# A change to a kernel

A Trainium2 kernel in raw Bass. Each change is traced through the code before it is run; then its result is given, and at the end why.

## The inputs

From the reference program:

~~~python
kernel_name = 'mk_gnn_ffn_d1_gnn_r8_6fe119'
~~~

The reference program's inputs, by name, type and shape:

~~~text
x: float32 [6250, 256]
src: int32 [200000]
dst: int32 [200000]
edge_attr_2: float32 [200000, 2]
L0_gnn_W_forward: float32 [64, 256]
L0_gnn_W_reverse: float32 [64, 256]
L0_gnn_attn_forward: float32 [1, 4, 64]
L0_ffn_gate_w: float32 [256, 16]
L0_ffn_gate_b: float32 [16]
L0_ffn_w1: float32 [16, 256, 512]
L0_ffn_b1: float32 [16, 512]
L0_ffn_w2: float32 [16, 512, 256]
L0_ffn_b2: float32 [16, 256]
L0_ffn_gamma: float32 [256]
L0_ffn_beta: float32 [256]
~~~

## The kernel

This version passes the check below. Parts that the changes do not touch are left out, as marked.

~~~python
from contextlib import ExitStack
import concourse.bass as bass
from concourse import mybir
F32 = mybir.dt.float32
BF16 = mybir.dt.bfloat16
I32 = mybir.dt.int32
U32 = mybir.dt.uint32
ALU = mybir.AluOpType
ACT = mybir.ActivationFunctionType
AX = mybir.AxisListType
ds = bass.ds
P = 128
N = 6250
D = 256
HD = 64
HEADS = 4
NT = -(-N // P)
NP = NT * P
LAST = N - (NT - 1) * P
U = 7
NG = NT // U
assert NG * U == NT and NG % 2 == 1
EDGES = 200000
K = 8
# ... lines 25 to 29 left out
W = 16
# ... lines 31 to 36 left out
MAXWIN = NP // W
# ... lines 38 to 42 left out
E = 16
F = 512
KC = D // P
FC = F // P
R5 = 4
LEAST = -(-2 * N // P // R5)
assert LEAST >= 6 and NT == 2 * (LEAST - 4) + NT % (LEAST - 4)
NJ = (2 * N + E * (P - 1)) // P + 1
NJ += -NJ % R5
CAP = -(-(N + P) // P) * P
# ... lines 53 to 59 stand in the diff
def after(eng, sem, count):
    if isinstance(count, int) and count <= 0:
        return
    eng.wait_ge(sem, count)
def settle(eng, turns):
    eng.sem_inc(turns, 1)
# ... lines 66 to 70 left out
def groups(eng, step):
    step(0)
    with eng.Fori(1, NG - 1) as i:
        step(i)
    step(NG - 1)
def alternate(eng, step):
    step(0, 0, 0)
    step(1, 1, 0)
    with eng.Fori(1, NG // 2) as k:
        for v in range(2):
            step(k * 2 + v, v, k)
    step(NG - 1, 0, NG // 2)
def build(nc, x, src, dst, attr, w_fwd, w_rev, w_fwd_t, w_rev_t, attn_t, gate_w, gate_b,
# ... lines 84 to 90 stand in the diff
                return ctx.enter_context(nc.sbuf_tensor(name, shape, dt))
            def ps(name, shape, dt=F32):
                return ctx.enter_context(nc.psum_tensor(name, shape, dt))
            def sem(name):
                return ctx.enter_context(nc.semaphore(name))
            return sb, ps, sem
        sb, _, sem = tensors(whole)
# ... lines 98 to 107 left out
        pad_row = sb("pad_row", [P, XROW])
        sent = [sem("rows_sent0"), sem("rows_sent1")]
        shared = sb("shared", [P, max(HEADS * (NP + W), E * FC * D)])
        w2_sb = shared[:, 0:E * FC * D].rearrange("p (e c d) -> p e c d", e=E, c=FC)
        w2_loaded = sem("second_weights_loaded")
        with ExitStack() as graph:
            gsb, _, _ = tensors(graph)
            acc = shared[0:MSG, 0:HEADS * (NP + W)].rearrange("p (h n) -> p h n", h=HEADS)
# ... lines 116 to 120 left out
def stage_edges(nc, tensors, g):
# ... lines 122 to 124 left out
    with ExitStack() as edges:
# ... lines 126 to 130 left out
        before = esb("before", [1, NCH], I32)
# ... lines 132 to 136 left out
        def gather(pool, s):
            for k in range(K):
                pool.indirect_dma_start(out=rows[:, s, k, :], out_offset=None, in_=table,
                                        in_offset=bass.IndirectOffsetOnAxis(ap=index[:, s, k:k + 1], axis=0))\
                    .then_inc(gathered[s], 16)
        with ExitStack() as ctx:
            sb, ps, sem = tensors(ctx)
# ... lines 144 to 150 left out
            xn = sb("xn", [P, U, D])
            lohi = xn[:, :, :].rearrange("p u d -> p (u d)")[:, 0:2 * NU].rearrange("p (m n) -> p m n", m=2)
# ... lines 153 to 164 left out
            p_xt = ps("p_xt", [P, 2, 512])
# ... lines 166 to 175 left out
            turns = sem("dve_turns")
# ... lines 177 to 193 left out
            s_first = sem("first_row")
# ... lines 195 to 203 left out
            with nc.Block() as block:
# ... lines 205 to 221 left out
                def _(pool):
                    pool.memset(ident[:, :], 0.0).then_inc(s_init, 1)
                    pool.wait_ge(s_init, 1)
                    pool.affine_select(out=ident[:, :], in_=ident[:, :], compare_op=ALU.not_equal, fill=1.0,
                                       base=0, pattern=[[-1, P]], channel_multiplier=1).then_inc(s_ident, 1)
                    pool.memset(ones[:, :], 1.0).then_inc(s_ident, 1)
                    pool.iota(iota_w[:, :], pattern=[[1, W]], base=0, channel_multiplier=0,
                              allow_small_or_imprecise_dtypes=True).then_inc(s_ident, 1)
                    pool.memset(acc[:, :, :], 0.0)
                    for v in range(2):
                        pool.wait_ge(s_stored[v], 16 * ((NG + 1 - v) // 2))
                    pool.wait_ge(s_max, NG)
# ... lines 234 to 237 left out
                def _(act):
                    def copy(t, u):
                        act.wait_ge(s_xt, t + 1)
                        after(act, s_tab, t - reuse(u, 2, U) + 1)
                        act.activation(xn_t[:, u % 2, :, :], p_xt[:, u % 2, 0:D].rearrange("p (c n) -> p c n", c=KC),
                                       ACT.Copy).then_inc(s_xtc, 1)
                    def table_copy(t, u, i, v, k):
# ... lines 245 to 248 left out
                        act.activation(tab[:, v, u, :], p_tab[:, u % 2, 0:ROW], ACT.Copy).then_inc(s_tabc, 1)
# ... lines 250 to 254 left out
                    def step(i, v, k):
                        for u in range(U):
                            copy(i * U + u, u)
                            if u:
                                table_copy(i * U + u - 1, u - 1, i, v, k)
                            if u == U - 3 and not (isinstance(i, int) and i == NG - 1):
                                act.wait_ge(s_xn, (i + 1) * U)
                                deviation(i + 1)
                        table_copy(i * U + U - 1, U - 1, i, v, k)
                        act.wait_ge(s_tabc, (i + 1) * U)
                        act.dma_start(tv[i] if isinstance(i, int) else
                                      tv[ds(i, 1)].rearrange("g p u c -> (g p) u c"), tab[:, v, :, :])\
                           .then_inc(s_stored[v], 16)
# ... lines 268 to 270 left out
                def _(pe):
# ... lines 272 to 294 left out
                    def step(i):
                        for u in range(U):
                            transpose(i * U + u, u)
                            if u:
                                product(i * U + u - 1, u - 1)
                        product(i * U + U - 1, U - 1)
# ... lines 301 to 319 left out
                    pe.wait_ge(s_first, 2)
# ... lines 321 to 332 left out
                def _(dve):
# ... lines 334 to 348 left out
                    base = done[0]
                    def step(i, v, k):
                        n = base + 2 * i
                        dve.wait_ge(s_x, 16 * (i + 1))
                        for u in range(U):
                            last = dve.bn_stats(stats[:, u, :], token_rows[:, ds(i * U + u, 1), 0:D]
                                                .rearrange("p a d -> p (a d)"))
                        last.then_inc(s_chain, 1)
                        dve.wait_ge(s_chain, n + 1)
                        settle(dve, turns)
                        for u in range(U):
                            last = dve.bn_aggr(mv[:, u, :], stats[:, u, :])
                        last.then_inc(s_mv, 1)
                        dve.wait_ge(s_rstd, i + 1)
                        dve.reciprocal(rstd[:, :], rstd[:, :]).then_inc(s_chain, 1)
                        dve.wait_ge(s_chain, n + 2)
                        for u in range(U):
                            after(dve, s_xt, (i - 1) * U + u + 1)
                            dve.tensor_scalar(xn[:, u, :], token_rows[:, ds(i * U + u, 1), 0:D]
                                              .rearrange("p a d -> p (a d)"),
                                              mv[:, u, 0:1], rstd[:, u:u + 1], ALU.subtract, ALU.mult)\
                               .then_inc(s_xn, 1)
                        if not (isinstance(i, int) and i == 0):
                            largest(i - 1, 1 - v)
# ... lines 373 to 390 left out
                    dve.wait_ge(s_max, NG)
# ... lines 392 to 402 left out
                    for m, of in enumerate((p_xt, p_tab)):
                        dve.tensor_copy(row[m][:, 0:4 * UB], of[0:1, 0, 0:4 * UB])
                        dve.tensor_copy(row[m][:, 4 * UB:NU], of[0:1, 1, 0:3 * UB]).then_inc(s_first, 1)
                    dve.wait_ge(s_first, 2)
                    by_chunk = [row[m].rearrange("p (c u) -> p c u", u=UPC) for m in range(3)]
                    base, most, widest, count, until = (chunk[:, m, :] for m in range(5))
# ... lines 409 to 447 left out
        with ExitStack() as ctx:
            sb, ps, sem = tensors(ctx)
# ... lines 450 to 470 left out
            turns = sem("pool_turns")
# ... lines 472 to 488 left out
            def chunks(eng, begin, step, begun=0):
                loaded = begin(0)
                for s in range(begun, RING):
                    step(s, s, 0, loaded)
                with eng.Fori(1, NIT) as it:
                    loaded = begin(it)
# ... lines 495 to 507 left out
            with nc.Block() as block:
                @block.sync
                def _(sp):
                    def step(c, s, it, _):
                        after(sp, gathered[s], 16 * K * it)
                        sp.dma_start(index[:, s, :], src[c] if isinstance(c, int)
                                     else src[ds(c, 1)].rearrange("a p k -> (a p) k")).then_inc(index_ready[s], 16)
# ... lines 515 to 517 left out
                    def step(c, s, it, _):
                        pool.wait_ge(index_ready[s], 16 * (it + 1))
                        after(pool, rows_used, c - RING + 1)
                        after(pool, rev_part, c - RING + 1)
                        settle(pool, turns)
                        gather(pool, s)
                    chunks(pool, lambda it: None, step, EARLY)
                @block.scalar
                def _(act):
                    def step(c, s, it, _):
                        v = s % 2
                        after(act, rows_used, c)
                        act.activation(attr_p, attr_all[:, :, ds(c * K, K)], ACT.Copy)\
                           .then_inc(attr_ready, 1)
                        act.wait_ge(gathered[s], 16 * K * (it + 1))
                        after(act, msg_ready, c - 1)
                        for k in range(K):
                            last = act.activation(p_part[:, v, k, :], rows[:, s, k, COLS:COLS + HD], ACT.Copy,
                                                  scale=attr_all[:, 1, ds(c * K + k, 1)])
                        last.then_inc(rev_part, 1)
                        act.wait_ge(score_ready, c + 1)
                        after(act, val_ready, c)
                        act.activation(ex_p, score[:, v, :, :], ACT.Exp, bias=neg_shift[:, 0:1])\
                           .then_inc(exp_ready, 1)
# ... lines 542 to 546 left out
                    def step(c, s, it, loaded):
                        v = s % 2
                        pe.wait_ge(msg_ready, c + 1)
                        pe.wait_ge(val_ready, c + 1)
                        after(pe, added, UPC * (c - 1))
                        sum_units(pe, p_win[:, v, :], v, hot_ex[:, v, :, :, :], UPC).then_inc(summed, 1)
                        with pe.If(loaded[s] > EXTRA - 1):
                            ahead, = load(pe, before[:, ds(c, 1)], NCH * (MAXWIN + 1))
                            with pe.Fori(0, loaded[s] >> 13) as j:
                                pe.wait_ge(x_hot, ahead + j + 1)
                                sum_units(pe, p_x[:, :], v, hot_ex_x[:, :, :, :], 1).then_inc(x_summed, 1)
                            pe.nop()
                    chunks(pe, begin, step)
                @block.vector
                def _(dve):
# ... lines 562 to 565 left out
                    def add_window(psum, node):
                        to = acc[:, :, ds(node, W)]
                        return dve.tensor_tensor(to, to, psum.rearrange("p (h w) -> p h w", h=HEADS), ALU.add)
                    def step(c, s, it, loaded):
# ... lines 570 to 579 left out
                        if isinstance(c, int) and c == 0:
                            dve.wait_ge(s_iota, 1)
                        after(dve, val_ready, c)
                        dve.tensor_tensor(hot[:, :, :],
                                          dst_rel[:, ds(c * K, K)].unsqueeze(2).broadcast_to([P, K, W]),
# ... lines 585 to 588 left out
                        dve.tensor_tensor(raw[:, :, :], part[:, :, HD:COLS], rev_p, ALU.add).then_inc(raw_ready, 1)
                        dve.wait_ge(raw_ready, c + 1)
                        dve.scalar_tensor_tensor(out=score[:, v, :, :], in0=raw[:, :, :], scalar=0.2, in1=raw[:, :, :],
                                                 op0=ALU.mult, op1=ALU.max).then_inc(score_ready, 1)
                        if not isinstance(c, int) or c > 0:
# ... lines 594 to 600 left out
                        dve.tensor_tensor(msg[:, v, :, 0:HD], part[:, :, 0:HD], p_part[:, v, :, :], ALU.add)\
# ... lines 602 to 604 left out
                        dve.tensor_tensor(
                            hot_ex[:, v, :, :, :],
                            hot[:, :, :].unsqueeze(2).broadcast_to([P, K, HEADS, W]),
                            ex_p.unsqueeze(3).broadcast_to([P, K, HEADS, W]), ALU.mult)\
                           .then_inc(val_ready, 1)
                        extra_windows(c, s, loaded[s])
                    def finish(c, s):
                        words = load(dve, firsts[:, ds(c * UPC, UPC)], NP - 1)
# ... lines 613 to 617 left out
                    def extra_windows(c, s, word):
                        with dve.If(word > EXTRA - 1):
                            ahead, = load(dve, before[:, ds(c, 1)], NCH * (MAXWIN + 1))
                            here = dst_rel[:, ds(c * K, K)]
                            dve.tensor_scalar(rel_x[:, :], here, float(W), FAR, ALU.is_lt, ALU.mult)
                            dve.tensor_copy(iota_x[:, :], iota_w[:, :])
                            dve.drain()
                            dve.tensor_tensor(rel_x[:, :], rel_x[:, :], here, ALU.add)
                            dve.drain()
                            dve.tensor_tensor(rel_x[:, :].rearrange("p (u k) -> p u k", u=UPC),
                                              rel_x[:, :].rearrange("p (u k) -> p u k", u=UPC),
                                              behind[:, ds(c * UPC, UPC)].unsqueeze(2).broadcast_to([P, UPC, KU]),
                                              ALU.add)
                            dve.drain()
                            with dve.Fori(0, word >> 13) as j:
# ... lines 633 to 636 left out
                                dve.tensor_tensor(
                                    hot_ex_x[:, :, :, :],
                                    hot_x[:, :, :].unsqueeze(2).broadcast_to([P, K, HEADS, W]),
                                    ex_p.unsqueeze(3).broadcast_to([P, K, HEADS, W]), ALU.mult)\
                                   .then_inc(x_hot, 1)
                                dve.tensor_scalar(iota_x[:, :], iota_x[:, :], float(W), None, ALU.add)
                                dve.wait_ge(x_summed, ahead + j + 1)
                                node = nc.s_assert_within(first_of(word) + j * W, 0, NP - 1)
# ... lines 645 to 648 left out
                    dve.tensor_copy(iota_p, iota_w[:, :]).then_inc(s_iota, 1)
                    chunks(dve, begin, step)
                    finish(NCH - 1, RING - 1)
def stage_nodes(nc, tensors, g):
# ... lines 653 to 658 stand in the diff
    GB = 4
    GROUPS = [(0, GB), (GB, U)]
    with ExitStack() as ctx:
        sb, ps, sem = tensors(ctx)
# ... lines 663 to 676 left out
        xn = sb("xn3", [P, 2, U, XROW])
# ... lines 678 to 706 left out
        p_g = ps("p_g", [P, GB, 512])
        p_t = ps("p_t", [P, 2, 512])
        p_l = ps("p_l", [P, 512])
        p_n = ps("p_n", [P, 2, 256])
# ... lines 711 to 728 left out
        s_nm = sem("normalised3")
# ... lines 730 to 739 left out
        s_slot = sem("slot_steps")
        s_ready = sem("slots_ready")
        s_c = sem("constants3")
# ... lines 743 to 748 stand in the diff
            return isinstance(i, int) and i == NG - 1
        def first(i):
            return isinstance(i, int) and i == 0
        with nc.Block() as block:
            @block.sync
# ... lines 754 to 759 stand in the diff
                    rows = nc.values_load_multi_w_load_instructions(
                        run_end[:, e:e + 4], engines=[sp.engine], min_val=0, max_val=SLOTS - P)[1]
                    for row in rows:
# ... lines 763 to 768 stand in the diff
                pool.memset(pad_expert[:, :], float(E)).then_inc(s_c2, 1)
# ... lines 770 to 776 stand in the diff
                                          (region, E, CAP, 0), (token, U, P, 1)):
                    pool.iota(tile[:, :], pattern=[[by, n]], base=0, channel_multiplier=rows,
                              allow_small_or_imprecise_dtypes=True).then_inc(s_c, 1)
                pool.iota(total[:, :, 0], pattern=[[CAP, E]], base=0, channel_multiplier=0,
                          allow_small_or_imprecise_dtypes=True).then_inc(s_c, 1)
                pool.wait_ge(s_c2, 4)
                pool.affine_select(out=earlier[:, :], in_=earlier[:, :], compare_op=ALU.is_gt, fill=0.0,
                                   base=0, pattern=[[1, P]], channel_multiplier=-1).then_inc(s_c, 1)
                for pad in (pad_expert, pad_far):
                    pool.affine_select(out=pad[:, :], in_=pad[:, :], compare_op=ALU.is_ge, fill=0.0,
                                       base=-LAST, pattern=[[0, 1]], channel_multiplier=1).then_inc(s_c, 1)
                pool.memset(restart[:, :, 0:1], 0.0).then_inc(s_c, 1)
                def step(i, v, k):
                    if not first(i):
                        dispatch(i - 1, 1 - v)
                def dispatch(i, v):
                    pool.wait_ge(s_nm, (i + 1) * U)
                    pool.wait_ge(s_ready, i + 1)
                    settle(pool, pool_turns)
                    for n in range(G):
                        pool.indirect_dma_start(
                            out=dispatched, out_offset=bass.IndirectOffsetOnAxis(ap=slot_i[:, v, n:n + 1], axis=0),
                            in_=xn[:, v, n // 2, :], in_offset=None, bounds_check=SLOTS - 1, oob_is_err=False)\
                            .then_inc(sent[v], 16)
                alternate(pool, step)
                dispatch(NG - 1, 0)
            @block.scalar
            def _(act):
                act.wait_ge(s_top, 1)
                act.activation(eps4[:, :], top4[:, :], ACT.Exp, bias=neg_shift[0:HEADS, 0:1]).then_inc(s_eps, 1)
                def stage(i):
                    for u in range(U):
                        t = i * U + u
                        after(act, s_gt, t - reuse(u, GB, U) + 1)
                        act.activation(staged[:, u % GB, :, :], acc[:, :, ds(t * P, P)], ACT.Copy).then_inc(s_st, 1)
                def totals(i):
                    act.wait_ge(s_pre, i + 1)
                    after(act, s_slot, STEPS * i)
                    act.activation(total[:, :, 1:1 + G], p_n[:, 1, 0:E * G].rearrange("p (e g) -> p e g", g=G),
                                   ACT.Copy).then_inc(s_tot, 1)
                def step(i, v, k):
                    if not first(i):
                        totals(i - 1)
                    if not final(i):
# ... lines 821 to 826 stand in the diff
                    for u in range(U):
                        t = i * U + u
                        act.wait_ge(s_xt, t + 1)
                        after(act, s_l, t - reuse(u, 2, U) + 1)
                        act.activation(xt[:, u % 2, :, :],
                                       p_t[:, u % 2, 0:D].rearrange("p (c n) -> p c n", c=KC), ACT.Copy)\
                           .then_inc(s_xc, 1)
                    if not final(i):
                        deviation(i + 1)
# ... lines 836 to 840 left out
                alternate(act, step)
                totals(NG - 1)
# ... lines 843 to 847 left out
            def _(pe):
# ... lines 849 to 854 left out
                pe.wait_ge(s_c, CONSTANTS)
# ... lines 856 to 878 left out
                def step(i, v, k):
                    if not first(i):
                        counts(i - 1)
                    if not final(i):
                        sums(i + 1)
                    after(pe, s_lg, i)
                    for u in range(U):
                        t = i * U + u
                        pe.wait_ge(s_nm, t + 1)
                        after(pe, s_xc, t - reuse(u, 2, U) + 1)
                        for c in range(KC):
                            last = pe.transpose(p_t[:, u % 2, c * P:(c + 1) * P],
                                                xn[:, v, u, c * P:(c + 1) * P], ident[:, :])
                        last.then_inc(s_xt, 1)
                        if u:
                            product(i, u - 1)
                    product(i, U - 1)
                sums(0)
                alternate(pe, step)
                counts(NG - 1)
            @block.vector
            def _(dve):
# ... lines 901 to 915 left out
                dve.wait_ge(s_c, CONSTANTS)
# ... lines 917 to 960 left out
                def best_two(i, v, k):
# ... lines 962 to 987 left out
                    dve.tensor_tensor(xn[:, v, :, D + 2], best[:, :, 1], best[:, :, 0], ALU.subtract)
                    dve.tensor_copy(xn[:, v, :, D + 1], top_g[:, :, 1])
                    dve.tensor_copy(xn[:, v, :, D], token[:, :]).then_inc(s_top2, 1)
                    dve.wait_ge(s_top2, 2 * i + 2)
                    dve.tensor_scalar(token[:, :], token[:, :], float(U * P), None, ALU.add)
                def statistics(i, v):
                    dve.wait_ge(s_x1, (i + 1) * U)
                    settle(dve, turns)
# ... lines 996 to 999 left out
                    after(dve, s_nm, i * U)
                    settle(dve, turns)
# ... lines 1002 to 1004 left out
                def inverse(i):
# ... lines 1006 to 1008 left out
                    dve.scalar_tensor_tensor(out=nmr[:, :], in0=mv[:, :, 0], scalar=-1.0, in1=rstd[:, :],
                                             op0=ALU.mult, op1=ALU.mult).then_inc(s_rc, 1)
                def step(i, v, k):
                    if not first(i):
                        slots(i - 1, 1 - v)
                    if not final(i):
                        attention(i + 1, 1 - v, k + v)
                        statistics(i + 1, 1 - v)
                    best_two(i, v, k)
                    if not final(i):
                        inverse(i + 1)
# ... lines 1020 to 1022 left out
                alternate(dve, step)
                slots(NG - 1, 0)
# ... lines 1025 to 1028 left out
                link(dve.tensor_reduce(ntile[:, :], many[:, :, :], AX.X, ALU.add))
                link(dve.tensor_tensor_scan(ends[:, :], ones[:, 0:E], ntile[:, :], 0.0, ALU.mult, ALU.add))
# ... lines 1031 to 1033 left out
                link(dve.tensor_reduce(expert_f[:, :], cmp[:, :, :], AX.X, ALU.add))
                link(dve.tensor_tensor(cmp[:, :, :], cmp[:, :, :], by_tile, ALU.mult))
                link(dve.tensor_reduce(start[:, :], cmp[:, :, :], AX.X, ALU.max))
                link(dve.tensor_tensor(start[:, :], iota_j[:, :], start[:, :], ALU.subtract))
                link(dve.tensor_scalar(row_f[:, :], expert_f[:, :], float(CAP), None, ALU.mult))
                link(dve.scalar_tensor_tensor(out=row_f[:, :], in0=start[:, :], scalar=float(P), in1=row_f[:, :],
                                              op0=ALU.mult, op1=ALU.add))
                link(dve.tensor_scalar(row_f[:, :], row_f[:, :], float(E * CAP), None, ALU.min))
                link(dve.tensor_scalar(expert_f[:, :], expert_f[:, :], float(E - 1), None, ALU.min))
                link(dve.tensor_scalar(turn_f[:, :], iota_j[:, 0:NJ // R5], float(R5), None, ALU.mult))
                link(dve.tensor_tensor(turn_f[:, :], ends[:, E - 1:E].broadcast_to([P, NJ // R5]), turn_f[:, :],
                                       ALU.is_gt))
                link(dve.tensor_reduce(turns_f[:, :], turn_f[:, :], AX.X, ALU.add))
                link(dve.tensor_scalar(turns_f[:, :], turns_f[:, :], -2.0, None, ALU.add))
# ... lines 1048 to 1050 left out
def stage_experts(nc, tensors, g):
    token_rows, expert_of_tile, row_of_tile, more_turns, expert_f, sent = (
        g[n] for n in ("token_rows", "expert_of_tile", "row_of_tile", "more_turns", "expert_f", "sent"))
    ident, eps, dispatched, expert_rows, w2_sb, w2_loaded = (
        g[n] for n in ("ident", "eps", "dispatched", "expert_rows", "w2_sb", "w2_loaded"))
    with ExitStack() as ctx:
        sb, ps, sem = tensors(ctx)
# ... lines 1058 to 1069 stand in the diff
        xt = sb("xt4", [P, 2, KC, P])
        hid_t = sb("hid_t", [P, 2, FC, P])
        b2_t = sb("b2_t", [P, R5, D])
        ys = sb("ys", [P, R5, D])
        p_x = ps("p_x4", [P, 2, 512])
        p_h = ps("p_h", [P, 2, 2, 512])
        p_y = ps("p_y", [P, 2, 512])
        turns = sem("pool_turns4")
# ... lines 1078 to 1080 left out
        s_b2 = [sem(f"b2_loaded{u}") for u in range(R5)]
        s_t = sem("xs_transposed")
        s_tc = sem("xt_copied")
        s_h = sem("hidden_summed")
        s_r = sem("relu_done_act")
        s_rv = sem("relu_done_dve")
        s_w1 = [sem(f"first_weights_loaded{u}") for u in range(R5)]
# ... lines 1088 to 1096 stand in the diff
        s_xb = sem("beta_added")
        s_gone = [sem(f"result_scattered{u}") for u in range(R5)]
        def turns_of(eng, step):
            more, = nc.values_load_multi_w_load_instructions(more_turns[:, :], engines=[eng.engine],
# ... lines 1101 to 1112 left out
        def load(eng, of, i, first, n, most=E - 1):
            return nc.values_load_multi_w_load_instructions(
                of[:, ds(i * R5 + first, n)], engines=[eng.engine], min_val=0, max_val=most)[1]
        with nc.Block() as block:
            @block.gpsimd
            def _(pool):
# ... lines 1119 to 1128 stand in the diff
                        .then_inc(s_xb, 1)
                more, = nc.values_load_multi_w_load_instructions(more_turns[:, :], engines=[pool.engine],
                                                                 min_val=LEAST - 2, max_val=NJ // R5 - 2)[1]
                for r in range(R5):
# ... lines 1133 to 1148 left out
                for r in range(R5):
                    pool.wait_ge(s_gone[r], n * 16)
                pool.wait_ge(s_xb, NT)
            @block.sync
            def _(sp):
                AHEAD = R5 - 1
                state = {}
                def fetch(j, r, e, row):
                    after(sp, s_h, j - R5 + 1)
                    sp.dma_start(w1_r[:, r, :, :], g["w1"][ds(e, 1)].rearrange("a (c p) f -> (a p) c f", p=P))\
# ... lines 1159 to 1165 stand in the diff
                                 .partition_broadcast(P)).then_inc(s_b2[r], 16)
                def step(j, r, i, last):
                    if behind(r, last, AHEAD):
                        return
                    if r == 0:
                        state["e"] = load(sp, expert_of_tile, i, AHEAD, 1 if last else R5)
                        state["row"] = load(sp, row_of_tile, i, AHEAD, 1 if last else R5, E * CAP)
                    fetch(j + AHEAD, (r + AHEAD) % R5, state["e"][r], state["row"][r])
                for v in range(2):
                    sp.wait_ge(sent[v], 16 * 2 * U * ((NG + 1 - v) // 2))
# ... lines 1176 to 1181 left out
            def _(act):
                def rows_t(j, u):
                    act.wait_ge(s_t, j + 1)
                    after(act, s_h, j - 1)
                    act.activation(xt[:, u, :, :], p_x[:, u, 0:D].rearrange("p (c n) -> p c n", c=KC), ACT.Copy)\
                       .then_inc(s_tc, 1)
                def odds_of(j, r, i):
                    act.wait_ge(s_xs[r], 16 * (i + 1))
                    after(act, s_weight, 4 * (j - R5) + 4)
                    act.activation(odds[:, r:r + 1], xs[:, r, D + 2:D + 3], ACT.Exp).then_inc(s_odds, 1)
                def relu(j, u, e):
                    act.wait_ge(s_h, j + 1)
                    after(act, s_y, j - 1)
                    for c in range(FC // 2):
                        last = act.activation(hid_t[:, u, c, :], p_h[:, u, 0, c * P:(c + 1) * P], ACT.Relu,
                                              bias=b1_sb[:, ds(e * FC + c, 1)])
                    last.then_inc(s_r, 1)
                state = {}
                def step(j, r, i, last):
                    if r == 0:
                        state["e"] = load(act, expert_of_tile, i, 0, R5)
                    odds_of(j, r, i)
# ... lines 1204 to 1215 stand in the diff
                rows_t(1, 1)
                act.wait_ge(s_b1, 16)
                turns_of(act, step)
            @block.tensor
            def _(pe):
                def rows_t(j, r, i):
                    pe.wait_ge(s_xs[r % R5], 16 * (i + r // R5 + 1))
                    after(pe, s_tc, j - 1)
                    for c in range(KC):
                        last = pe.transpose(p_x[:, r % 2, c * P:(c + 1) * P], xs[:, r % R5, c * P:(c + 1) * P],
# ... lines 1226 to 1238 left out
                def second_layer(j, u, e):
                    pe.wait_ge(s_r, j + 1)
                    pe.wait_ge(s_rv, j + 1)
                    after(pe, s_ys, j - 1)
                    for c in range(FC):
                        last = pe.matmul(p_y[:, u, 0:D], hid_t[:, u, c, :], w2_sb[:, ds(e, 1), c, :]
# ... lines 1245 to 1251 left out
                def step(j, r, i, last):
                    u = r % 2
                    if r == 0:
                        experts[0] = load(pe, expert_of_tile, i, 0, R5)
                    if not behind(r, last, 1):
                        first_layer(j + 1, 1 - u, r + 1, i)
                    if not behind(r, last, 2):
                        rows_t(j + 2, r + 2, i)
                    second_layer(j, u, experts[0][r])
                turns_of(pe, step)
            @block.vector
            def _(dve):
                state = {}
                def relu(j, u, e):
                    dve.wait_ge(s_h, j + 1)
                    after(dve, s_y, j - 1)
                    for c in range(FC // 2, FC):
                        last = dve.tensor_scalar(hid_t[:, u, c, :], p_h[:, u, 1, (c - FC // 2) * P:(c - FC // 2 + 1) * P],
                                                 b1_sb[:, ds(e * FC + c, 1)], 0.0, ALU.add, ALU.max)
                    last.then_inc(s_rv, 1)
                def step(j, r, i, last):
                    if r == 0:
                        state["e"] = load(dve, expert_of_tile, i, 0, R5)
                    relu(j, r % 2, state["e"][r])
                    after(dve, s_gone[r], 16 * i)
                    dve.wait_ge(s_xs[r], 16 * (i + 1))
# ... lines 1278 to 1287 stand in the diff
                                             in1=second[:, r:r + 1], op0=ALU.subtract, op1=ALU.mult)\
                       .then_inc(s_weight, 1)
                    dve.wait_ge(s_weight, 4 * j + 2)
                    dve.reciprocal(first_w[:, r:r + 1], first_w[:, r:r + 1]).then_inc(s_weight, 1)
                    dve.wait_ge(s_weight, 4 * j + 3)
# ... lines 1293 to 1327 stand in the diff
        s_rc = sem("rstd_ready5")
        s_nm = sem("normalised5")
        s_gm = sem("gamma_applied")
        s_f = sem("final_ready")
        s_out = [sem(f"final_stored{v}") for v in range(2)]
        turns = sem("dve_turns5")
        last_k = NG // 2
        with nc.Block() as block:
            def tiles(i):
                return [(0, U, P)] if not final(i) else [(0, U - 1, P), (U - 1, 1, LAST)]
            def final(i):
                return isinstance(i, int) and i == NG - 1
            def loads(k):
                return 32 * (k + 1)
            def dram(rows, i, u, n, real):
                if isinstance(i, int):
                    t = i * U + u
                    return rows[t * P:(t + n - 1) * P + real, :].rearrange("(u p) d -> p u d", p=real)
                return rows.rearrange("(g u p) d -> g p u d", p=P, u=U)[ds(i, 1), :, u:u + n]                    .rearrange("g p u d -> (g p) u d")
            @block.sync
            def _(sp):
                whole_groups = g["out"][0:(NG - 1) * U * P, :]
# ... lines 1350 to 1357 stand in the diff
                        to = g["out"] if isinstance(i, int) else whole_groups
                        sp.dma_start(dram(to, i, u, n, real), out_rows[0:real, v, u:u + n, :]).then_inc(s_out[v], 16)
                def step(i, v, k):
                    load(i, v)
                    if isinstance(i, int) and i == 0:
                        sp.dma_start(gamma[:, :], g["gamma"].partition_broadcast(P)).then_inc(s_g, 16)
                    if not (isinstance(i, int) and i < 2):
                        store(i - 2, v)
                alternate(sp, step)
                store(NG - 2, 1)
                store(NG - 1, 0)
                sp.wait_ge(s_out[0], 16 * (last_k + 2))
# ... lines 1370 to 1380 stand in the diff
                    act.wait_ge(s_rc, 2 * i + 2)
                    for u in range(U):
# ... lines 1383 to 1423 stand in the diff
                    after(dve, s_nm, i * U)
                    settle(dve, turns)
                    for u in range(U):
                        last = dve.bn_aggr(mv[:, u, :], stats[:, u, :])
                    last.then_inc(s_mv, 1)
                    dve.wait_ge(s_sd, i + 1)
                    dve.reciprocal(rstd[:, :], rstd[:, :]).then_inc(s_rc, 1)
                    dve.wait_ge(s_rc, 2 * i + 1)
                    dve.scalar_tensor_tensor(out=nmr[:, :], in0=mv[:, :, 0], scalar=-1.0, in1=rstd[:, :],
                                             op0=ALU.mult, op1=ALU.mult).then_inc(s_rc, 1)
                    after(dve, s_out[v], 16 * k)
                    for u in range(U):
                        dve.wait_ge(s_nm, i * U + u + 1)
                        dve.tensor_tensor(out_rows[:, v, u, :], p_norm[:, u % RN, 0:D], gamma[:, :], ALU.mult)\
                           .then_inc(s_gm, 1)
                dve.wait_ge(s_g, 16)
                alternate(dve, step)
def tile_row(rows, t, at=0, n=D):
    if isinstance(t, int):
        return rows[:, t, at:at + n]
    return rows[:, ds(t, 1), at:at + n].rearrange("p a d -> p (a d)")
def kernel(**inputs):
# ... lines 1446 to 1451 left out
    dst = np.pad(a["dst"], (0, pad), constant_values=NP - 1).reshape(NCH, K, P).transpose(2, 0, 1)
    attr = np.pad(a["edge_attr_2"], ((0, pad), (0, 0)), mode="edge").reshape(NCH, K, P, 2).transpose(2, 3, 0, 1)
    arrays = {
        "x": np.pad(a["x"], ((0, NP - N), (0, 0))),
# ... lines 1456 to 1474 left out
    for name, value in arrays.items():
        value = np.ascontiguousarray(value)
        feeds[f"in_{name}"] = value
        given[name] = nc.dram_tensor(f"in_{name}", value.shape, mybir.dt.from_np(value.dtype),
                                     kind="ExternalInput").ap()
    out = nc.dram_tensor("out", (N, D), F32, kind="ExternalOutput").ap()
# ... lines 1481 to 1483 left out
~~~

## The check

Each version is built for the chip and then run in the instruction-level simulator with its race detector on. The run must end, and the outputs must be finite and agree with the reference within bounds. A version can fail by a data race, a semaphore race, a deadlock, NaN or inf, wrong values, a read of memory that it has not written, or a refusal by the build. The simulator fills memory that was never written with NaN and refuses most reads of bytes that still belong to an earlier tile.

## Change 1, to the kernel above

~~~diff
--- before.py
+++ after.py
@@ -53,7 +53,7 @@
 SLOTS = E * CAP + P
 XROW = D + 3
 STEPS = 5
-CONSTANTS = 14
+CONSTANTS = 15
 FAR = 1.0e6
 LN_EPS = 1e-5
 HEADROOM = 40.0
@@ -84,7 +84,7 @@
           w1, b1, w2, b2, gamma, beta, out):
     table = nc.dram_tensor("node_table", (NP, ROW), F32).ap()
     dispatched = nc.dram_tensor("dispatched", (SLOTS, XROW), F32).ap()
-    expert_rows = nc.dram_tensor("expert_rows", (2 * NP, D), F32).ap()
+    expert_rows = nc.dram_tensor("expert_rows", (NP + P, D), F32).ap()
     with ExitStack() as whole:
         def tensors(ctx):
             def sb(name, shape, dt=F32):
@@ -653,6 +653,7 @@
     token_rows, expert_f, expert_of_tile, row_of_tile, more_turns, run_end, pad_row, dispatched = (
         g[n] for n in ("token_rows", "expert_f", "expert_of_tile", "row_of_tile", "more_turns", "run_end",
                        "pad_row", "dispatched"))
+    expert_rows = g["expert_rows"]
     ident, ones, eps, acc, run_max, neg_shift, sent = (
         g[n] for n in ("ident", "ones", "eps", "acc", "run_max", "neg_shift", "sent"))
     G = 2 * U
@@ -743,6 +744,7 @@
         s_c2 = sem("constants3_chain")
         s_run = sem("run_ends_ready")
         s_pad = sem("padding_written")
+        s_kept = [sem("rows_kept0"), sem("rows_kept1")]
         turns = sem("dve_turns3")
         pool_turns = sem("pool_turns3")
         def final(i):
@@ -754,6 +756,12 @@
             def _(sp):
                 sp.dma_start(gate_w[:, :, :], g["gate_w"].rearrange("(c p) e -> p c e", p=P)).then_inc(s_in, 16)
                 sp.dma_start(gate_b[:, :], g["gate_b"].partition_broadcast(P)).then_inc(s_in, 16)
+                kv = expert_rows[0:NP, :].rearrange("(g u p) d -> g p u d", p=P, u=U)
+                def step(i, v, k):
+                    sp.wait_ge(s_nm, (i + 1) * U)
+                    sp.dma_start(kv[i] if isinstance(i, int) else
+                                 kv[ds(i, 1)].rearrange("g p u d -> (g p) u d"), xn[:, v, :, 0:D]).then_inc(s_kept[v], 16)
+                alternate(sp, step)
                 sp.wait_ge(s_run, 1)
                 sp.wait_ge(s_c, CONSTANTS)
                 for e in range(0, E, 4):
@@ -763,6 +771,8 @@
                         sp.dma_start(dispatched[ds(row, P), :], pad_row[:, :]).then_inc(s_pad, 16)
                 sp.dma_start(dispatched[E * CAP:SLOTS, :], pad_row[:, :]).then_inc(s_pad, 16)
                 sp.wait_ge(s_pad, 16 * (E + 1))
+                for v in range(2):
+                    sp.wait_ge(s_kept[v], 16 * ((NG + 1 - v) // 2))
             @block.gpsimd
             def _(pool):
                 pool.memset(earlier[:, :], 1.0).then_inc(s_c2, 1)
@@ -770,7 +780,9 @@
                 pool.memset(pad_far[:, :], FAR).then_inc(s_c2, 1)
                 pool.memset(restart[:, :, :], 1.0).then_inc(s_c2, 1)
                 pool.memset(pad_row[:, 0:D], 0.0).then_inc(s_c, 1)
-                pool.memset(pad_row[:, D:D + 2], FAR).then_inc(s_c, 1)
+                pool.iota(pad_row[:, D:D + 1], pattern=[[1, 1]], base=NP, channel_multiplier=1,
+                          allow_small_or_imprecise_dtypes=True).then_inc(s_c, 1)
+                pool.memset(pad_row[:, D + 1:D + 2], FAR).then_inc(s_c, 1)
                 pool.memset(pad_row[:, D + 2:XROW], 0.0).then_inc(s_c, 1)
                 pool.memset(ones_b[:, :], 1.0).then_inc(s_c, 1)
                 for tile, n, by, rows in ((iota_e, E, 1, 0), (iota_m, NT, P, 0), (iota_j, NJ, 1, 0),
@@ -821,6 +833,7 @@
                         stage(i + 1)
                     act.wait_ge(s_rc, 2 * i + 2)
                     after(act, sent[v], 16 * G * k)
+                    after(act, s_kept[v], 16 * k)
                     for u in range(U):
                         act.activation(xn[:, v, u, 0:D], tile_row(token_rows, i * U + u), ACT.Identity,
                                        bias=nmr[:, u:u + 1], scale=rstd[:, u:u + 1]).then_inc(s_nm, 1)
@@ -1058,12 +1071,11 @@
         w1_r = sb("w1_ring", [P, R5, KC, F])
         b1_sb = sb("b1_sb", [P, E * FC])
         second = sb("second", [P, R5])
-        is_first = sb("is_first", [P, R5])
         odds = sb("odds", [P, R5])
         first_w = sb("first_w", [P, R5])
         change = sb("change", [P, R5])
         weight = sb("weight", [P, R5])
-        own = sb("own", [P, 2, D])
+        b2_w = sb("b2_w", [P, 2, D])
         beta = sb("beta", [P, D])
         back = sb("back", [P, R5, 1], I32)
         xs = sb("xs", [P, R5, XROW])
@@ -1088,9 +1100,7 @@
         s_y = sem("result_summed")
         s_ys = sem("result_ready")
         s_bi = sem("back_index_ready")
-        s_first = sem("first_known")
-        s_own = sem("own_row_ready")
-        s_sum = sem("bias_added")
+        s_bw = sem("weighted_bias_ready")
         s_odds = sem("odds_ready")
         s_weight = sem("weight_steps")
         s_beta = sem("beta_loaded")
@@ -1119,10 +1129,11 @@
                 def step(j, r, i, last):
                     pool.wait_ge(s_bi, j + 1)
                     pool.wait_ge(s_ys, j + 1)
+                    after(pool, s_gone[(r - 1) % R5], 16 * i + (16 if r else 0))
                     settle(pool, turns)
                     pool.indirect_dma_start(
                         out=expert_rows, out_offset=bass.IndirectOffsetOnAxis(ap=back[:, r, :], axis=0),
-                        in_=ys[:, r, :], in_offset=None, bounds_check=2 * NP - 1, oob_is_err=False)\
+                        in_=ys[:, r, :], in_offset=None, compute_op=ALU.add)\
                         .then_inc(s_gone[r], 16)
                 def with_beta(t):
                     pool.tensor_tensor(tile_row(token_rows, t), tile_row(token_rows, t), beta[:, :], ALU.add)\
@@ -1159,7 +1170,7 @@
                         .then_inc(s_w1[r], 16)
                     after(sp, s_t, j - R5 + 1)
                     after(sp, s_bi, j - R5 + 1)
-                    after(sp, s_own, j - R5 + 1)
+                    after(sp, s_odds, j - R5 + 1)
                     sp.dma_start(xs[:, r, :], dispatched[ds(row, P), :]).then_inc(s_xs[r], 16)
                     after(sp, s_ys, j - R5 + 1)
                     sp.dma_start(b2_t[:, r, :], g["b2"][ds(e, 1), :].rearrange("a d -> (a d)")
@@ -1204,12 +1215,13 @@
                     relu(j, r % 2, state["e"][r])
                     if not behind(r, last, 2):
                         rows_t(j + 2, r % 2)
-                    own_row(j, r)
-                def own_row(j, r):
-                    act.wait_ge(s_first, j + 1)
+                    weigh_bias(j, r, i)
+                def weigh_bias(j, r, i):
+                    act.wait_ge(s_weight, 4 * j + 4)
+                    act.wait_ge(s_b2[r], 16 * (i + 1))
                     after(act, s_ys, j - 1)
-                    act.activation(own[:, r % 2, :], xs[:, r, 0:D], ACT.Copy, scale=is_first[:, r:r + 1])\
-                       .then_inc(s_own, 1)
+                    act.activation(b2_w[:, r % 2, :], b2_t[:, r, :], ACT.Copy, scale=weight[:, r:r + 1])\
+                       .then_inc(s_bw, 1)
                 act.dma_start(b1_sb[:, :], g["b1"]).then_inc(s_b1, 16)
                 act.dma_start(beta[:, :], g["beta"].partition_broadcast(P)).then_inc(s_beta, 16)
                 rows_t(0, 0)
@@ -1278,10 +1290,7 @@
                     dve.tensor_tensor(second[:, r:r + 1], xs[:, r, D + 1:D + 2], expert_f[:, ds(j, 1)], ALU.is_equal)\
                        .then_inc(s_second, 1)
                     dve.wait_ge(s_second, j + 1)
-                    dve.tensor_scalar(is_first[:, r:r + 1], second[:, r:r + 1], -1.0, 1.0, ALU.mult, ALU.add)\
-                       .then_inc(s_first, 1)
-                    dve.scalar_tensor_tensor(out=back[:, r, :], in0=second[:, r:r + 1], scalar=float(NP),
-                                             in1=xs[:, r, D:D + 1], op0=ALU.mult, op1=ALU.add).then_inc(s_bi, 1)
+                    dve.tensor_copy(back[:, r, :], xs[:, r, D:D + 1]).then_inc(s_bi, 1)
                     dve.wait_ge(s_odds, j + 1)
                     dve.tensor_scalar(first_w[:, r:r + 1], odds[:, r:r + 1], 1.0, None, ALU.add).then_inc(s_weight, 1)
                     dve.scalar_tensor_tensor(out=change[:, r:r + 1], in0=odds[:, r:r + 1], scalar=1.0,
@@ -1293,35 +1302,24 @@
                     dve.scalar_tensor_tensor(out=weight[:, r:r + 1], in0=change[:, r:r + 1], scalar=1.0,
                                              in1=first_w[:, r:r + 1], op0=ALU.add, op1=ALU.mult).then_inc(s_weight, 1)
                     dve.wait_ge(s_y, j + 1)
-                    dve.wait_ge(s_b2[r], 16 * (i + 1))
-                    dve.tensor_tensor(p_y[:, r % 2, 0:D], p_y[:, r % 2, 0:D], b2_t[:, r, :], ALU.add)\
-                       .then_inc(s_sum, 1)
-                    dve.wait_ge(s_sum, j + 1)
-                    dve.wait_ge(s_weight, 4 * j + 4)
-                    dve.wait_ge(s_own, j + 1)
+                    dve.wait_ge(s_bw, j + 1)
                     dve.scalar_tensor_tensor(out=ys[:, r, :], in0=p_y[:, r % 2, 0:D], scalar=weight[:, r:r + 1],
-                                             in1=own[:, r % 2, :], op0=ALU.mult, op1=ALU.add).then_inc(s_ys, 1)
+                                             in1=b2_w[:, r % 2, :], op0=ALU.mult, op1=ALU.add).then_inc(s_ys, 1)
                 dve.wait_ge(s_b1, 16)
                 turns_of(dve, step)
     with ExitStack() as ctx:
         sb, ps, sem = tensors(ctx)
         gamma = sb("gamma", [P, D])
-        y0, y1, out_rows = (g["shared"][:, m * 2 * U * D:(m + 1) * 2 * U * D]
-                            .rearrange("p (v u d) -> p v u d", v=2, u=U) for m in range(3))
+        y0, out_rows = (g["shared"][:, m * 2 * U * D:(m + 1) * 2 * U * D]
+                            .rearrange("p (v u d) -> p v u d", v=2, u=U) for m in range(2))
         stats = sb("stats5", [P, U, 6])
         mv = sb("mv5", [P, U, 2])
         rstd = sb("rstd5", [P, U])
         nmr = sb("nmr5", [P, U])
-        ON_POOL = 4
         RN = 4
-        p_y1 = ps("p_y1", [P, U - ON_POOL, 512])
         p_norm = ps("p_norm", [P, RN, 512])
         s_g = sem("gamma_loaded")
         s_y0 = [sem(f"first_rows_loaded{v}") for v in range(2)]
-        s_y1 = [sem(f"second_rows_loaded{v}") for v in range(2)]
-        s_yc = sem("second_row_in_psum")
-        s_zd = sem("rows_added_dve")
-        s_zp = sem("rows_added_pool")
         s_bn = sem("stats_ready5")
         s_mv = sem("mean_var_ready5")
         s_sd = sem("deviation_ready5")
@@ -1350,8 +1348,8 @@
                 def load(i, v):
                     after(sp, s_nm, (i - 1) * U)
                     for u, n, real in (0, U - 1, P), (U - 1, 1, LAST if final(i) else P):
-                        for to, of, loaded in ((y0, expert_rows[0:NP], s_y0), (y1, expert_rows[NP:2 * NP], s_y1)):
-                            sp.dma_start(to[0:real, v, u:u + n, :], dram(of, i, u, n, real)).then_inc(loaded[v], 16)
+                        sp.dma_start(y0[0:real, v, u:u + n, :], dram(expert_rows[0:NP], i, u, n, real))\
+                          .then_inc(s_y0[v], 16)
                 def store(i, v):
                     sp.wait_ge(s_f, (i + 1) * U)
                     for u, n, real in tiles(i):
@@ -1370,11 +1368,6 @@
                 sp.wait_ge(s_out[1], 16 * last_k)
             @block.scalar
             def _(act):
-                def second_rows(i, v, k):
-                    act.wait_ge(s_y1[v], loads(k))
-                    after(act, s_zd, i * (U - ON_POOL))
-                    for u in range(ON_POOL, U):
-                        act.activation(p_y1[:, u - ON_POOL, 0:D], y1[:, v, u, :], ACT.Copy).then_inc(s_yc, 1)
                 def step(i, v, k):
                     act.wait_ge(s_mv, i + 1)
                     act.activation(rstd[:, :], mv[:, :, 1], ACT.Sqrt, bias=eps[:, 0:1]).then_inc(s_sd, 1)
@@ -1383,41 +1376,22 @@
                         after(act, s_gm, i * U + u - reuse(u, RN, U) + 1)
                         act.activation(p_norm[:, u % RN, 0:D], y0[:, v, u, :], ACT.Identity, bias=nmr[:, u:u + 1],
                                        scale=rstd[:, u:u + 1]).then_inc(s_nm, 1)
-                    if not final(i):
-                        second_rows(i + 1, 1 - v, k + v)
-                second_rows(0, 0, 0)
                 alternate(act, step)
             @block.gpsimd
             def _(pool):
-                def add_rows(i, v, k):
-                    pool.wait_ge(s_y0[v], loads(k))
-                    pool.wait_ge(s_y1[v], loads(k))
-                    for u in range(ON_POOL):
-                        pool.tensor_tensor(y0[:, v, u, :], y0[:, v, u, :], y1[:, v, u, :], ALU.add).then_inc(s_zp, 1)
                 def step(i, v, k):
-                    if not final(i):
-                        add_rows(i + 1, 1 - v, k + v)
                     for u in range(U):
                         t = i * U + u
                         pool.wait_ge(s_gm, t + 1)
                         pool.tensor_tensor(out_rows[:, v, u, :], out_rows[:, v, u, :], tile_row(token_rows, t), ALU.add)\
                             .then_inc(s_f, 1)
-                add_rows(0, 0, 0)
                 alternate(pool, step)
             @block.vector
             def _(dve):
-                on_dve = U - ON_POOL
                 def step(i, v, k):
                     dve.wait_ge(s_y0[v], loads(k))
-                    for u in range(ON_POOL, U):
-                        dve.wait_ge(s_yc, i * on_dve + u - ON_POOL + 1)
-                        dve.tensor_tensor(y0[:, v, u, :], y0[:, v, u, :], p_y1[:, u - ON_POOL, 0:D], ALU.add)\
-                           .then_inc(s_zd, 1)
+                    settle(dve, turns)
                     for u in range(U):
-                        if u < ON_POOL:
-                            dve.wait_ge(s_zp, i * ON_POOL + u + 1)
-                        else:
-                            dve.wait_ge(s_zd, i * on_dve + u - ON_POOL + 1)
                         last = dve.bn_stats(stats[:, u, :], y0[:, v, u, :])
                     last.then_inc(s_bn, 1)
                     dve.wait_ge(s_bn, i + 1)
~~~

### Trace

1. Hunks in order.
- `CONSTANTS` 14 to 15 (`s_c`).
- `expert_rows` becomes (NP + P, D) = (6400, 256).
- `stage_nodes` takes `expert_rows` and gains `s_kept[0..1]`.
- SP stores `xn[:, v, :, 0:D]` into `kv[i]`, then waits on `s_kept` at the end.
- `pad_row` column D becomes an iota from NP; column D+1 stays FAR.
- ACT waits on `s_kept[v]` before rewriting `xn`.
- `is_first`, `own`, `s_first`, `s_own`, `s_sum` go; `b2_w`, `s_bw` come.
- The Pool scatter waits on the previous slot's `s_gone`, accumulates, and drops the bounds check.
- SP `fetch` waits on `s_odds` instead of `s_own`.
- ACT `weigh_bias` replaces `own_row`.
- DVE: `back` is a copy of the token column; `ys = p_y*weight + b2_w`.
- Last stage: `y1`, `p_y1`, `second_rows`, `add_rows` and their semaphores go; `out_rows` moves to m = 1; a `settle` is added.

2. `s_c` count. Printed increments after the change: `pad_row` 4, `ones_b` 1, iota loop 5, `total` 1, `earlier` 1, two pad selects 2, `restart` 1. The sum is 15, equal to `CONSTANTS`.

3. Kept rows. NT = 49, NP = 6272, NG = 7. Groups 0, 2, 4, 6 use v = 0 and groups 1, 3, 5 use v = 1. `s_kept[0]` ends at 64 and `s_kept[1]` at 48; the final waits are 16·(8//2) = 64 and 16·(7//2) = 48.
- Read after write: `sp.wait_ge(s_nm, (i + 1) * U)` covers the seven activations on `xn[:, v, u, 0:D]`.
- Write after read: ACT in group 2 (k = 1) waits for `s_kept[0]` ≥ 16, the store of group 0. Group 6 (k = 3) waits for 48, the stores of groups 0, 2, 4.
- Can two stores be in flight on one semaphore? The store of group 2 needs `s_nm` ≥ 21, which comes only after ACT has seen 16.
- DVE writes columns D to D+2, outside the store's range.
- A cycle? The two gate loads are issued before the loop, and `s_nm` depends on neither `s_run` nor `s_pad`, whose DMAs come later.
Rows 0 to 6271 are written before the block ends.

4. Who writes rows 6272 to 6399? The pad index is NP + p, at most 6399, so it lies inside the tensor without a bounds check. `kv` covers `expert_rows[0:NP, :]` only, and no printed line but the scatter writes the last 128 rows. The scatter has `compute_op=ALU.add`, and the Trainium skill, "DMA: Bandwidth & Descriptors", states that an accumulating DMA reads its destination before writing it. A tile with padding therefore adds finite `ys` rows onto NaN-filled bytes. The result stays in rows 6272 and above, and the last stage loads only `expert_rows[0:NP]`, so no output receives it. The check names refusal for bytes of an earlier tile and NaN fill for unwritten ones. Whether the simulator stops at a NaN in an accumulate's DRAM destination, the Trainium skill does not say. This is an open risk, met at the first padded tile.

5. Unique indices. Within a tile, real tokens of one expert are distinct and below NP; partition p of `pad_row` uses NP + p. Rows 6250 to 6271 are pushed out by `pad_far` at dispatch with `bounds_check=SLOTS - 1`; `slots` itself is left out. A tile that reads past a run's padding would meet unwritten `dispatched` rows; `row_f` is clamped by `min` to `E * CAP`, the all-pad tile.

6. Ordering of accumulates. The same page requires a wait on the earlier DMA's semaphore. For j = 0: `s_gone[3]` ≥ 0, skipped. For j = 1: `s_gone[0]` ≥ 16. For j = 4 (i = 1, r = 0): `s_gone[3]` ≥ 16, scatter 3. For j = 6: `s_gone[1]` ≥ 32, scatter 5. Each scatter follows the full completion of its predecessor, so the chain is serial. The driver of Pool's `step` is left out. Each `s_gone[r]` has at most one DMA in flight.

7. Reuse of `xs[:, r, :]`. The fetch of tile j overwrites the slot of tile j−4. Its readers:
- PE transpose: `s_t` ≥ j−3.
- ACT `odds_of`: `s_odds` ≥ j−3, the new wait.
- DVE `second` and `back`: `s_bi` ≥ j−3, and the `back` copy itself follows `dve.wait_ge(s_second, j + 1)`.
The removed `own_row` was the fourth reader, so every remaining one is covered.

8. `weigh_bias`. `weight[:, r]` is read after `s_weight` ≥ 4j+4, the fourth increment of step j. Its next write, at step j+4, follows DVE's `wait_ge(s_bw, j + 1)` in step j. DVE's read of `weight` as a scalar has lost its direct wait on `s_weight`; it now waits on `s_bw`, which ACT raises only after seeing 4j+4. DVE's own read in `ys` j precedes the rewrite through `after(dve, s_gone[r], 16 * i)`, since scatter j waited on `s_ys`.
- `b2_t[:, r]`: loaded under `s_b2[r]`; refetched after `s_ys` ≥ j−3, which follows `s_bw` of that tile.
- `b2_w[:, r % 2]`: `after(act, s_ys, j - 1)` covers the read of tile j−2.
- `back[:, r]` and `ys[:, r]`: the `s_gone[r]` wait still stands.

9. A cycle between ACT and DVE? ACT step j: `odds_of(j)` needs `s_weight` ≥ 4(j−4)+4, already past. `relu(j)` needs `s_h` j+1. `rows_t(j+2)` needs `s_t` j+3, which PE issues in step j before `second_layer(j)`, after fetch j+2. That fetch needs `s_ys` ≥ j−1 and `s_odds` ≥ j−1. DVE's weight j needs `s_odds` j+1, raised earlier in the same ACT step. DVE then waits on `s_y` and `s_bw`. Every wait points backwards.

10. PSUM. `p_y` slot u is now only read by DVE, after `s_y`; PE's rewrite waits on `s_ys` ≥ j−1. The `scalar_tensor_tensor` has one PSUM tensor input, an SBUF scalar and an SBUF `in1`. The last stage falls from 7 banks to 4.

11. Values. Before: xn + w1(y1+b1) + w2(y2+b2), with `own` adding xn once. After: the kept xn plus two accumulates of `p_y*weight + b2*weight`. The sums agree up to rounding. Pad rows have x = 0, odds 1, `second` 0, so their `ys` is finite.

12. Last stage. `load` now issues two DMAs on `s_y0[v]` per group, 32 as `loads(k)` expects, the same as before. DVE waits on `s_y0[v]` before `bn_stats`; ACT reads `y0` after `s_mv`. Refill of group i waits on `s_nm` ≥ (i−1)·U, the normalising of group i−2. `out_rows` moves onto the old `y1` bytes of `shared`, formerly `w2_sb`, in a new block. In group 6, partitions 106 to 127 of tile u = 6 hold group 4's finite rows and are not stored. `stats` reuse: `bn_stats` of group i+1 follows the `s_sd` wait, which follows `s_mv`. `turns` is only incremented in the printed lines.

13. Operands. The float iota with `channel_multiplier=1` matches the `token` iota and 6399 is exact. Accumulation is issued from GpSimd, the engine that the DMA page requires. SBUF use shrinks slightly.

14. Weighing. No race, miscount or cycle follows from the printed lines. The riskiest new access is the accumulating scatter: its ordering is closed by `after(pool, s_gone[(r - 1) % R5], ...)`, its base rows by the final `s_kept` waits. The accumulate onto unwritten rows 6272 to 6399 remains, confined by `expert_rows[0:NP]`. If the simulator objects there, the failure would be an unwritten read or a NaN. The forecast is a pass, with that risk substantial.

Verdict before the run: it passes the check (chance of passing: 57 in 100).

### Result

The version passed the check. It also gave the right result on a Trainium2 chip.

## Why change 1 passed

A near version failed with a data race:

~~~text
RaceCondition: Single-core race (core 0)
WRITE(xs) without proper synchronization with prior op READ(xs) which is Activation instruction #2255, but this WRITE is only synchronized with Activation instructions through #2253. The current op is SDMA packets on HWDGE queue of SP (qSPDynamicHW) engines 0,1,2,3,4,5,6,7,8,9,10,11,12,13,14,15 (#249 on engine 0).
Prior Instruction I-6714 : ACT Activation wait:S[xs_loaded0]>=16 out=[dt.float32@odds_set:[[4, 128], [1, 1]]] in=[dt.float32@xs_set+258:[[1036, 128], [1, 1]], 0, 1, 0] func=ActivationFunctionType.Exp  update:S[odds_ready]++1
[cut]
~~~

From that version to this one:

~~~diff
--- before.py
+++ after.py
@@ -1171,4 +1171,5 @@
                     after(sp, s_t, j - R5 + 1)
                     after(sp, s_bi, j - R5 + 1)
+                    after(sp, s_odds, j - R5 + 1)
                     sp.dma_start(xs[:, r, :], dispatched[ds(row, P), :]).then_inc(s_xs[r], 16)
                     after(sp, s_ys, j - R5 + 1)
~~~

The place most easily broken is the refill of the `xs` ring. `fetch` overwrites `xs[:, r, :]`, the slot of tile j−4, and every reader of that tile must have finished. The old `after(sp, s_own, j - R5 + 1)` covered ScalarE, since `own_row` followed `odds_of` in the same step. With `own_row` removed, `odds_of` is ScalarE's remaining printed reader of `xs`, and `after(sp, s_odds, j - R5 + 1)` waits on that activation's own increment. The rule comes from the message: a DMA write must be ordered after each earlier read of the same bytes.

The near version lacks that line. Its message names the pair: the write to `xs` from SP's queue, and the Exp activation I-6714 reading `xs_set+258`, column D + 2, after `xs_loaded0` ≥ 16 and raising `odds_ready`. That is tile 0 in slot 0, so the write is likely the fetch of tile 4. The waits on `s_h`, `s_t` and `s_bi` ordered it only through ScalarE instruction #2253, while the read is #2255. The `s_ys` wait would cover the read, but it stands after the `xs` DMA.

The accumulating scatters are serialised by `after(pool, s_gone[(r - 1) % R5], ...)`; the Trainium skill, "DMA: Bandwidth & Descriptors", requires that wait. No run without it is shown.

The trace in hindsight. Step 7 decided it: it listed the three remaining readers of `xs` and matched `odds_of` to the new `s_odds` wait. Step 4's doubt is settled: accumulating onto the unwritten rows 6272 to 6399 did not stop the simulator, and the chip run gave the right result; that doubt was weighed too heavily. Step 5 rested on the left-out `slots` and the `pad_far` handling, step 6 on the left-out driver of Pool's `step`, and step 9 on the left-out `first_layer` and `behind`.

To carry over. When a change removes a reader of a ring slot together with the semaphore that the refilling DMA waited on, list the remaining readers per engine and check that each one is covered by a wait that stands before that DMA is issued, not after it.
